# A change to a kernel

A Trainium2 kernel in raw Bass. Each change is traced through the code before it is run; then its result is given, and at the end why.

## The inputs

The reference program's inputs, by name, type and shape:

~~~text
L0_attn_x: float32 [4, 1024, 128]
L0_attn_qkv_w: float32 [384, 128]
L0_attn_temperature: float32 [16, 1, 1]
L0_attn_proj_w: float32 [128, 128]
L0_attn_proj_b: float32 [128]
L0_ffn_weight_q: int8 [128, 128]
L0_ffn_weight_scale: float32 [128]
L0_ffn_bias: float32 [128]
L1_attn_Wq: float32 [128, 128]
L1_attn_Wk: float32 [128, 128]
L1_attn_Wv: float32 [128, 128]
L1_attn_q_gamma: float32 [8]
L1_attn_q_beta: float32 [8]
L1_attn_k_gamma: float32 [8]
L1_attn_k_beta: float32 [8]
L1_attn_Wo: float32 [128, 128]
L1_attn_bo: float32 [128]
L1_ffn_w_gate: int32 [384, 128]
L1_ffn_w_up: int32 [384, 128]
L1_ffn_w_down: int32 [128, 384]
~~~

## The kernel

This version passes the check below. Parts that the changes do not touch are left out, as marked.

~~~python
from contextlib import ExitStack
import numpy as np
import concourse.bass as bass
from concourse import mybir
ALU = mybir.AluOpType
ACT = mybir.ActivationFunctionType
AX = mybir.AxisListType
F32 = mybir.dt.float32
F32R = mybir.dt.float32r
BF16 = mybir.dt.bfloat16
I32 = mybir.dt.int32
I8 = mybir.dt.int8
P = 128
B, S, C = 4, 1024, 128
H, D = 16, 8
GH = 4
GB = H // GH
HR = P // GH
HALF = 512
NH2 = S // HALF
KT = S // P
TC = HALF // P
NCH = B * S // HALF
HID = 384
NJ = HID // P
PARTS = 2
PRODUCTS = PARTS * PARTS
SLOTS = 3
PS = 6
KB = 3
VB = 3
RING = 3
ACC, SIDE = 6, 7
LN_EPS = 1e-5
MAGIC = float(3 << 22)
RSQRT_SEED = 0x5F3759DF
BOUND = 60.0
NR = GH * TC
CHUNKS = [(0, 0), (0, 1), (0, 2), (0, 3), (1, 0), (0, 4), (1, 1), (0, 5),
          (1, 2), (0, 6), (1, 3), (0, 7), (1, 4), (1, 5), (1, 6), (1, 7)]
PASSES = [(layer, c // NH2, c % NH2, g) for layer, c in CHUNKS for g in range(GB)]
NP = len(PASSES)
def keys_of(layer, qh):
    return HALF * (qh + 1) if layer else S
def pass_steps(layer, qh):
    out = []
    for kt in range(keys_of(layer, qh) // P):
        lo = max(kt * P - qh * HALF, 0) if layer else 0
        out.append((kt, lo, HALF - lo, layer == 1 and kt * P >= qh * HALF))
    return out
STEPS = []
FIRST, LAST_STEP = [], []
for p_, (layer_, b_, qh_, g_) in enumerate(PASSES):
    FIRST.append(len(STEPS))
    w_ = pass_steps(layer_, qh_)
    for r_, x_ in enumerate(w_):
        STEPS.append((p_, *x_, r_ == 0, r_ == len(w_) - 1))
    LAST_STEP.append(len(STEPS) - 1)
NS = len(STEPS)
MASKED = [2 * sum(x[4] for x in STEPS[:s + 1]) for s in range(NS)]
PASS_AT = {s: p for p, s in enumerate(FIRST)}
def passes_of(layer, c):
    return [p for p, (l, b, qh, g) in enumerate(PASSES) if (l, b * NH2 + qh) == (layer, c)]
def first_slot(p):
    return (2 * FIRST[p] - 3) // 2 if p else 0
LN_UNITS = [("dve", "ln_stats", 0, 1.3), ("dve", "ln_aggr", 0, 1.2), ("dve", "ln_rs1", 0, 1.0),
            ("dve", "ln_rs2", 0, 1.2), ("dve", "ln_out", 0, 1.0)]
PREP = [("pe", "qkv", t, 0.6) for t in range(TC)] + \
       [("dve", "square", 0, 1.3), ("dve", "norms", 0, 1.3), ("dve", "rs1", 0, 1.2), ("dve", "rs2", 0, 1.2),
        ("dve", "scale", 0, 1.3), ("dve", "temp", 0, 0.7)] + \
       [("pe", "qkT", 1, 1.5), ("pe", "qkT", 0, 1.5)]
ATTN = [("dve", "bias", 0, 0.7), ("dve", "recip", 0, 0.6), ("dve", "attn", 0, 0.7)]
MID = ATTN + [("pe", "proj", 0, 0.8)] + LN_UNITS + \
      [("dve", "amax", 0, 1.4), ("dve", "quant", 0, 1.0), ("dve", "round", 0, 1.3), ("pe", "xqT", 0, 0.5),
       ("dve", "ffn_bias", 0, 0.7), ("pe", "ffn", 0, 1.0), ("dve", "add", 0, 0.7)] + \
      [(e, n + "_x" if n == "ln_out" else n, k, t) for e, n, k, t in LN_UNITS] + \
      [("pe", "normT", 0, 0.7)] + [("pe", "qkv", t, 0.6) for t in range(TC)] + \
      [("dve", "square", 0, 1.3), ("dve", "norms", 0, 1.3), ("dve", "rs1", 0, 1.5), ("dve", "rs2", 0, 1.6),
       ("dve", "scale", 0, 1.3), ("dve", "rope0", 0, 1.3), ("dve", "rope1", 0, 1.5), ("dve", "rope2", 0, 1.3),
       ("dve", "rope3", 0, 1.3), ("pe", "qkT", 1, 1.5), ("pe", "qkT", 0, 1.5)]
LAST = ATTN + [("pe", "proj", 0, 0.8)] + LN_UNITS + [("pe", "normT", 0, 0.7)] + \
       [("pe", w, j, 0.8) for j in range(NJ) for w in ("gate", "up")] + \
       [("pe", "down", t, 0.3) for t in range(TC)] + \
       [(e, n + "_y" if n == "ln_out" else n, k, t) for e, n, k, t in LN_UNITS]
TURNED = [("dve", "bias", 0, 0.7), ("pe", "attnT", 0, 0.7)] + LAST[len(ATTN):]
CONSTS = [("dve", "weights", 0, 2.0), ("dve", "centre", 0, 2.0), ("dve", "rot", 0, 2.0), ("dve", "rot", 1, 2.0)]
UNITS = {"prep": PREP, "mid": MID, "last": LAST, "consts": CONSTS}
def act_time(s):
    return 2 * (0.117 + 2 * STEPS[s][3] * 0.00083)
def pe_time(s):
    return 0.45 + 1.1 * STEPS[s][3] / HALF
def side_order():
    at = [0.0]
    for s in range(NS):
        at.append(at[-1] + act_time(s) + (0.6 if STEPS[s][6] else 0.0))
    at += [at[-1] + 2.0, at[-1] + 4.0]
    jobs = []
    for c in range(2, NCH):
        after = first_slot(passes_of(0, c // NH2 * NH2 - NH2 - 1)[-1]) + 3 if c >= 2 * NH2 else 0
        jobs.append(dict(name="prep", c=c, after=after, due=first_slot(passes_of(0, c // NH2 * NH2)[0]) - 4))
    for c in range(NCH):
        after = LAST_STEP[passes_of(0, c)[-1]] + 7
        jobs.append(dict(name="mid", c=c, after=after, due=min(first_slot(passes_of(1, c)[0]) - 4, after + 28)))
    for c in range(NCH - 1):
        after = LAST_STEP[passes_of(1, c)[-1]] + 7
        jobs.append(dict(name="last", c=c, after=after, due=min(after + 32, NS)))
    jobs.append(dict(name="consts", c=0, after=3, due=16))
    for j in jobs:
        j.update(n=0, ready=0.0)
    jobs.sort(key=lambda j: (j["due"], j["c"]))
    out = [[] for _ in range(NS + 1)]
    out[0].append(("prep", 1, "pe", "qkT", 1))
    out[1].append(("prep", 1, "pe", "qkT", 0))
    turns = [LAST_STEP[p] + 3 for p in range(NP - GB, NP)]
    dve, lag, held = at[3], 0.0, 0
    for s in range(2, NS + 1):
        lag = min(max(0.0, lag + (pe_time(s) if s < NS else 1.0) - (at[s + 1] - at[s])), 1.0)
        running = {}
        for j in jobs:
            if j["n"] < len(UNITS[j["name"]]) and (j["name"] not in running):
                running[j["name"]] = j
        live = sorted(running.values(), key=lambda j: (j["due"], j["c"]))
        unit = lambda j: UNITS[j["name"]][j["n"]]
        started = lambda j: j["after"] <= s or (unit(j)[1] == "bias" and j["after"] - 12 <= s)
        done = False
        for p in range(NP - GB, NP):
            if LAST_STEP[p] + 3 == s:
                out[s].append((None, p, "pe", "turn", p))
                dve, lag, done = max(dve, at[s + 1] + 1.0) + 0.7, lag + 0.75, True
        for j in live:
            if done or not started(j):
                continue
            e, what, k, cost = unit(j)
            if e != "pe" or j["ready"] > at[s + 1] + 0.8 or s < held or what == "gate" and s + 1 in turns:
                continue
            if lag > 0.8 and j["due"] - s > sum(2.0 if u[0] == "pe" else 0.7 for u in UNITS[j["name"]][j["n"]:]):
                continue
            out[s].append((j["name"], j["c"], e, what, k))
            j["n"] += 1
            lag += 0.9
            dve = max(dve, at[s + 1] + (2.6 if what == "gate" else 1.0)) + cost
            j["ready"] = dve
            held = s + 2 if what == "gate" else 0
            done = True
        for j in live:
            while j["n"] < len(UNITS[j["name"]]) and started(j):
                e, what, k, cost = unit(j)
                if e != "dve" or dve > at[min(s + 2, NS + 2)] + 0.4:
                    break
                out[s].append((j["name"], j["c"], e, what, k))
                j["n"] += 1
                dve = max(dve, at[s + 1]) + cost
                j["ready"] = dve
                if what == "recip":
                    j["after"] = s + 4
    for j in jobs:
        j["left"] = UNITS[j["name"]][j["n"]:]
    return out, jobs
SIDE_ORDER, JOBS = side_order()
FIRST_KEYS = [("prep", 1, "pe", "qkT", 1), ("prep", 1, "pe", "qkT", 0)]
HEAD_ORDER = [("prep", 0, *u[:3]) for u in PREP] + [("prep", 1, *u[:3]) for u in PREP[:-2]]
END_ORDER = [(j["name"], j["c"], *u[:3]) for j in sorted(JOBS, key=lambda j: j["c"]) for u in j["left"]]
END_ORDER += [(None, NP - 1, "pe", "turn", NP - 1)] + [("last", NCH - 1, *u[:3]) for u in TURNED]
def number_fills():
    out, n = {}, 0
    for name, c, e, what, k in HEAD_ORDER + [x for items in SIDE_ORDER for x in items] + END_ORDER:
        if e == "pe":
            out[name, c, what, k] = n
            n += 1
    return out
FILL = number_fills()
def slot_of(name, c, what, k):
    for s, items in enumerate(SIDE_ORDER):
        for x in items:
            if (x[0], x[1], x[3], x[4]) == (name, c, what, k):
                return s
    return -1 if name == "prep" and c < 2 else NS + 1
def load_slot(n):
    return LAST_STEP[n * GB + GB - 1] + 6
def check_order():
    for p, (layer, b, qh, g) in enumerate(PASSES):
        job = ("prep", "mid")[layer]
        if p >= GB:
            for c in range(b * NH2, b * NH2 + (NH2 if layer == 0 else qh + 1)):
                assert slot_of(job, c, "qkT", 0) < first_slot(p) - 1, (p, c)
        for c in range((b + 2) * NH2, min((b + 3) * NH2, NCH)):
            assert slot_of(job, c, "qkv", TC - 1) > max(FIRST[p - VB + 1], 0) + 3 if p >= VB else True, (p, c)
    for n, (layer, c) in enumerate(CHUNKS[:-RING - 1]):
        assert slot_of(("mid", "last")[layer], c, "attn", 0) < load_slot(n + RING), (layer, c)
check_order()
class Chain:
    def __init__(self, eng, sem):
        self.eng, self.sem, self.n = eng, sem, 0
    def step(self, ins):
        self.n += 1
        ins.then_inc(self.sem, 1)
        return self.n
    def need(self):
        self.eng.wait_ge(self.sem, self.n)
    def link(self, ins):
        self.step(ins)
        self.need()
def bc(ap, shape):
    return ap.to_broadcast(shape)
def rsqrt_begin(v, ch, y, x, t):
    ch.link(v.tensor_scalar(t.bitcast(I32), x.bitcast(I32), 1, None, ALU.logical_shift_right))
    ch.link(v.tensor_scalar(y.bitcast(I32), t.bitcast(I32), -1.0, float(RSQRT_SEED), ALU.mult, ALU.add))
def rsqrt_newton(v, ch, y, x, t):
    ch.link(v.scalar_tensor_tensor(out=t, in0=y, scalar=-0.5, in1=y, op0=ALU.mult, op1=ALU.mult))
    ch.link(v.tensor_tensor(t, t, x, ALU.mult))
    ch.link(v.scalar_tensor_tensor(out=y, in0=t, scalar=1.5, in1=y, op0=ALU.add, op1=ALU.mult))
def rsqrt(v, ch, y, x, t):
    rsqrt_begin(v, ch, y, x, t)
    for _ in range(3):
        rsqrt_newton(v, ch, y, x, t)
def program(nc, a, ctx):
    sb = lambda n, s, d: ctx.enter_context(nc.sbuf_tensor(n, s, d))
    sem = lambda n: ctx.enter_context(nc.semaphore(n))
    parts_dram = nc.dram_tensor("parts_scratch", (2, 2, B, GB * P, S), F32, kind="Internal").ap()
    o_dram = nc.dram_tensor("o_scratch", (len(CHUNKS), GB * P, HALF), F32, kind="Internal").ap()
    r_dram = nc.dram_tensor("r_scratch", (len(CHUNKS), H * HALF), F32, kind="Internal").ap()
    shift_dram = nc.dram_tensor("shift_scratch", (GH * PARTS, HALF), F32, kind="Internal").ap()
    x_all = sb("x_all", [P, NCH, TC, C], F32)
    ya = sb("ya", [P, TC, C], F32)
    oc = sb("oc", [P, RING, HALF], F32)
    oc_r = sb("oc_r", [P, RING, HALF], F32)
    oc_sum = sb("oc_sum", [P, RING, H * HALF // P], F32)
    v_all = sb("v_all", [P, 2, 2, KT, C], F32)
    w_qkv = sb("w_qkv", [P, 2, 3 * C], F32)
    w_out = sb("w_out", [P, 2, C], F32)
    w_ffn8 = sb("w_ffn8", [P, C // 4], I32)
    w_ffn = sb("w_ffn", [P, C], BF16)
    w_hid_i = sb("w_hid_i", [P, 3, HID], I32)
    w_hid = sb("w_hid", [P, 3, HID], F32)
    vecs = sb("vecs", [P, 4, C], F32)
    temp = sb("temp", [P, H], F32)
    gb = sb("gb", [P, 2, 2, D], F32)
    rope = sb("rope", [P, KT, 2, D], F32)
    rot = sb("rot", [P, 3, KT, 2, D], F32)
    tfac = sb("tfac", [P, H, D], F32)
    ident = sb("ident", [P, P], F32)
    ident_b = sb("ident_b", [P, P], BF16)
    q_st = sb("q_st", [P, KB, HALF], F32R)
    k_st = sb("k_st", [P, KB, S], F32R)
    v_st = sb("v_st", [P, VB, KT, GH, HR], F32)
    probs = sb("probs", [P, PS, 2, HALF], F32)
    oT = sb("oT", [P, RING, HALF], F32)
    rd = sb("rd", [P, TC, GH], F32)
    far = sb("far", [P, 2], I32)
    far_any = sb("far_any", [P, 1], I32)
    future = sb("future", [P, P], F32)
    row_max = sb("row_max", [P, GH, TC], F32)
    shift_parts = sb("shift_parts", [P, 4, GH, PARTS, TC], F32R)
    shiftT = sb("shiftT", [GH * PARTS * TC, P], F32)
    shift_st = sb("shift_st", [P, HALF], F32R)
    ones_st = sb("ones_st", [P, P], F32R)
# ... lines 257 to 264 left out
    tok = {}
    for name in ("mid", "last"):
        tok[name] = {
            "st": sb(f"{name}_tok", [P, 7, 2 * TC], F32), "bn": sb(f"{name}_bn", [P, TC, 6], F32),
# ... lines 269 to 277 left out
    ps = ctx.enter_context(nc.psum_tensor("ps", [P, 8, HALF], F32))
    acc, side = ps[:, ACC, :], ps[:, SIDE, :]
    side_b = side.bitcast(BF16)[:, 0:HALF]
    def slot(k):
        q = k % SLOTS
        return ps[:, 2 * q:2 * q + 2, :]
    w_in, late_in = sem("w_in"), sem("late_in")
    pool_consts, flags_made, late_consts = sem("pool_consts"), sem("flags_made"), sem("late_consts")
# ... lines 286 to 292 left out
    sums_copied = sem("sums_copied")
    o_out, o_in = [sem(f"o_out{n}") for n in range(RING)], [sem(f"o_in{n}") for n in range(RING)]
    recip_ready, r_out, r_in = sem("recip_ready"), sem("r_out"), [sem(f"r_in{n}") for n in range(RING)]
    side_filled, side_read = sem("side_filled"), sem("side_read")
    x_in = sem("x_in")
    named = lambda what: {n: sem(f"{n}_{what}") for n in job}
    qkv_copied = named("qkv_copied")
    v_stored = named("v_stored")
# ... lines 301 to 303 left out
    own = {n: sem(f"{n}_own") for n in ("prep", "mid", "last", "turn")}
# ... lines 305 to 310 left out
    NOUT = 2 * PARTS
    POOL_CONSTS = 10
    NLATE = 12 + NCH
# ... lines 314 to 317 left out
    def chunks_needed(layer, b, qh):
        return b * NH2 + (NH2 if layer == 0 else qh + 1)
    block = ctx.enter_context(nc.Block())
    @block.sync
    def _(sp):
        def load_x(c):
            if c > 0:
                sp.wait_ge(qkv_copied["prep"], c)
            sp.dma_start(xT[:], a["xT"][:, c * HALF:(c + 1) * HALF]).then_inc(x_in, 16)
        def rows(p, u, dst, cols, done):
            layer, b, qh, g = PASSES[p]
            sp.dma_start(dst.bitcast(F32), parts_dram[layer, u, b, g * P:(g + 1) * P, cols]).then_inc(done, 16)
        def load_rows(p):
            layer, b, qh, g = PASSES[p]
            sp.wait_ge(parts_out[layer_job[layer]], 16 * NOUT * chunks_needed(layer, b, qh))
            if p >= KB:
                sp.wait_ge(scores_ready, 2 * FIRST[p - KB + 1])
            keys = keys_of(layer, qh)
            rows(p, 1, k_st[:, p % KB, 0:keys], slice(0, keys), rows_in[p % KB])
            rows(p, 0, q_st[:, p % KB, :], slice(qh * HALF, (qh + 1) * HALF), rows_in[p % KB])
        def store_parts(name, c, u):
            sp.wait_ge(parts_ready[name], c * 2 + (2 - u))
            view = parts_dram[layer_job.index(name), u, c // NH2].rearrange("(r y) s -> r y s", y=PRODUCTS)
            for p in range(PARTS):
                y = slice(p, PRODUCTS, PARTS) if u else slice(p * PARTS, (p + 1) * PARTS)
                sp.dma_start(view[:, y, (c % NH2) * HALF:(c % NH2 + 1) * HALF],
                             bc(job[name]["part"][:, u, p, :].bitcast(F32).unsqueeze(1), [P, PARTS, HALF])
                             ).then_inc(parts_out[name], 16)
        def store_sums(p):
            sp.wait_ge(sums_copied, p + 1)
            sp.dma_start(o_dram[p // GB, p % GB * P:(p % GB + 1) * P, :], oT[:, p % RING, :]).then_inc(o_out[p % RING], 16)
        def load_sums(n):
            for p in range(n * GB, (n + 1) * GB):
                sp.wait_ge(o_out[p % RING], 16 * (p // RING + 1))
            if n >= RING:
                layer, c = CHUNKS[n - RING]
                sp.wait_ge(attn_ready[("mid", "last")[layer]], c + 1)
            heads = o_dram[n].rearrange("(h r) q -> h r q", r=HR)
            sp.dma_start(oc_sum[:, n % RING, :], heads[:, D, :].rearrange("h (s q) -> h s q", s=P // H)).then_inc(o_in[n % RING], 16)
            sp.dma_start(oc[:, n % RING, :], heads[:, 0:D, :]).then_inc(o_in[n % RING], 16)
        def store_recip(n, nth):
            sp.wait_ge(recip_ready, nth + 1)
            sp.dma_start(r_dram[n].rearrange("(p q) -> p q", p=P), oc_sum[:, n % RING, :]).then_inc(r_out, 16)
        def load_recip(n, nth):
            sp.wait_ge(r_out, 16 * (nth + 1))
            sp.dma_start(oc_r[:, n % RING, :], bc(r_dram[n].rearrange("(h q) -> h q", h=H).unsqueeze(1), [H, D, HALF])
                         ).then_inc(r_in[n % RING], 16)
        def store_out(c):
            sp.wait_ge(out_ready, c + 1)
            sp.dma_start(a["out"][c * HALF:(c + 1) * HALF, :].rearrange("(t p) c -> p t c", p=P), yo[:]).then_inc(y_out, 16)
# ... lines 368 to 397 left out
        store_parts("prep", 1, 0)
        for c in range(NCH):
            sp.dma_start(x_all[:, c, :, :], a["x"][c * HALF:(c + 1) * HALF, :]
                         .rearrange("(t p) c -> p t c", p=P)).then_inc(late_in, 16)
        sp.wait_ge(flags_made, 1)
        far_scores = sp.value_load(far_any[0:1, 0:1], min_val=0, max_val=1)
        def shift_rows(p):
            sp.wait_ge(shift_copied, p + 1)
            sp.dma_start(shift_dram.rearrange("r (t q) -> (r t) q", q=P), shiftT[:]).then_inc(shift_out, 16)
            sp.wait_ge(shift_out, p * 16 + 16)
            for h in range(GH):
                sp.dma_start(shift_st[h * HR:h * HR + PARTS, :].bitcast(F32),
                             shift_dram[h * PARTS:(h + 1) * PARTS, :]).then_inc(shift_in, 16)
        todo = [(first_slot(p), 0, "shifts", p, None) for p in range(NP)]
        for p in range(1, NP):
            layer, b, qh, g = PASSES[p]
            parts = [slot_of(layer_job[layer], c, "qkT", 0) for c in range(chunks_needed(layer, b, qh))]
            todo.append((max([first_slot(p - KB + 1) + 2 if p >= KB else 1] + [s + 1 for s in parts]), 3, "rows", p, None))
        for c in range(3, NCH):
            todo.append((slot_of("prep", c - 1, "qkv", TC - 1) + 1, 2, "x", c, None))
        for name in job:
            for c in range(2 if name == "prep" else 0, NCH):
                for u in (1, 0):
                    todo.append((slot_of(name, c, "qkT", u) + 1, 1, name, c, u))
        for c in range(NCH):
            todo.append((slot_of("last", c, "ln_out_y", 0) + 1, 4, "out", c, None))
        for p in range(NP - GB):
            todo.append((LAST_STEP[p] + 3, 5, "sums", p, None))
        recips = []
        for n, (layer, c) in enumerate(CHUNKS[:-1]):
            todo.append((load_slot(n), 6, "load sums", n, None))
            recips.append((slot_of(("mid", "last")[layer], c, "recip", 0), n))
        for nth, (s, n) in enumerate(sorted(recips)):
            todo.append((s + 1, 7, "recip", n, nth))
            todo.append((s + 3, 8, "load recip", n, nth))
        todo.sort(key=lambda x: x[:2])
        def steps(shifted):
            for _, _, what, n, u in todo:
                if what == "shifts":
                    if shifted:
                        shift_rows(n)
                elif what == "rows":
                    load_rows(n)
                elif what == "x":
                    load_x(n)
                elif what == "out":
                    store_out(n)
                elif what == "sums":
                    store_sums(n)
                elif what == "load sums":
                    load_sums(n)
                elif what == "recip":
                    store_recip(n, u)
                elif what == "load recip":
                    load_recip(n, u)
                else:
                    store_parts(what, n, u)
        with sp.If(far_scores > 0):
            steps(True)
        with sp.Else():
            steps(False)
        sp.wait_ge(y_out, 16 * NCH)
        for name in job:
            sp.wait_ge(parts_out[name], 16 * NOUT * NCH)
    @block.gpsimd
    def _(pool):
        g_ = nc.gpsimd
        g_.memset(ident[:], 0.0).then_inc(pool_consts, 1)
        pool.wait_ge(pool_consts, 1)
        g_.affine_select(out=ident[:], in_=ident[:], compare_op=ALU.not_equal, fill=1.0, base=0,
                         pattern=[[-1, P]], channel_multiplier=1).then_inc(pool_consts, 1)
        g_.memset(future[:], 0.0).then_inc(pool_consts, 1)
# ... lines 470 to 473 left out
        g_.memset(v_st[:, 0, :, :, D:D + 1], 1.0).then_inc(pool_consts, 1)
        g_.tensor_copy(ident_b[:], ident[:]).then_inc(pool_consts, 1)
        def store_v(name, c):
            pool.wait_ge(qkv_copied[name], c + 1)
            g_.tensor_copy(v_all[:, layer_job.index(name), c // NH2 % 2, tiles_of(c), :],
                           job[name]["qkv"][:, :, 2 * C:3 * C]).then_inc(v_stored[name], 1)
        def copy_v(p, t):
            layer, b, qh, g = PASSES[p]
            return g_.tensor_copy(v_st[:, p % VB, t, :, 0:D], v_all[:, layer, b % 2, t, g * GH * D:(g + 1) * GH * D]
                                  .rearrange("p t (h d) -> p t h d", d=D))
        def load_v(p):
            layer, b, qh, g = PASSES[p]
            if p >= VB:
                pool.wait_ge(sums_ready, FIRST[p - VB + 1])
            pool.wait_ge(v_stored[layer_job[layer]], chunks_needed(layer, b, qh))
            copy_v(p, slice(0, keys_of(layer, qh) // P)).then_inc(v_in, 1)
        def mask(s):
            for pr in range(2):
                k = 2 * s + pr
                pool.wait_ge(probs_ready, k + 1)
                block_ = probs[:, k % PS, :, 0:P]
                g_.affine_select(out=block_, in_=block_, compare_op=ALU.is_ge, fill=0.0, base=0,
                                 pattern=[[0, 2], [1, P]], channel_multiplier=-1).then_inc(masked, 1)
# ... lines 497 to 508 left out
        g_.memset(ones_st[:].bitcast(F32), 1.0).then_inc(pool_consts, 1)
        todo = [(s + 1, 0, "mask", s) for s in range(NS) if STEPS[s][4]]
        for p in range(1, NP):
            layer, b, qh, g = PASSES[p]
            got = [slot_of(layer_job[layer], c, "qkv", TC - 1) for c in range(chunks_needed(layer, b, qh))]
            todo.append((max([FIRST[p - VB + 1] + 2 if p >= VB else 0] + [s + 1 for s in got]), 2, "load", p))
        for name in job:
            for c in range(2 if name == "prep" else 0, NCH):
                todo.append((slot_of(name, c, "qkv", TC - 1) + 1, 1, name, c))
        todo.sort(key=lambda x: x[:2])
        for _, _, what, n in todo:
            if what == "mask":
                mask(n)
            elif what == "load":
                load_v(n)
            else:
                store_v(what, n)
    @block.scalar
    def _(act):
        def tanh(c, j):
            act.wait_ge(side_filled, FILL["last", c, "gate", j] + 1)
            nc.scalar.activation(th[:], side, ACT.Tanh, scale=0.5 / 127).then_inc(tanh_ready, 1)
        def copy_sums(p):
            act.wait_ge(sums_ready, LAST_STEP[p] + 1)
            if p - RING >= NP - GB:
                act.wait_ge(side_filled, FILL[None, p - RING, "turn", p - RING] + 1)
            elif p >= RING:
                act.wait_ge(o_out[p % RING], 16 * (p // RING))
            nc.scalar.activation(oT[:, p % RING, :], acc, ACT.Copy).then_inc(sums_copied, 1)
        for s in range(NS):
            p, kt, lo, w, m, first, last = STEPS[s]
            for pr in range(2):
                k = 2 * s + pr
                if pr == 0 and s >= PS // 2:
                    act.wait_ge(sums_ready, s - PS // 2 + 1)
                act.wait_ge(scores_ready, k + 1)
                nc.scalar.activation(probs[:, k % PS, :, 0:w], slot(k)[:, :, 0:w], ACT.Exp).then_inc(probs_ready, 1)
            if s >= 2 and STEPS[s - 2][6]:
                copy_sums(STEPS[s - 2][0])
            for name, c, e, what, j in SIDE_ORDER[s - 1] if s else []:
                if what == "gate":
                    tanh(c, j)
        for s in range(NS, NS + 2):
            for name, c, e, what, j in SIDE_ORDER[s - 1] if s <= NS + 1 else []:
                if what == "gate":
                    tanh(c, j)
            if STEPS[s - 2][6]:
                copy_sums(STEPS[s - 2][0])
        for name, c, e, what, j in END_ORDER:
            if what == "gate":
                tanh(c, j)
    @block.tensor
    def _(pe):
        mm, tp = nc.tensor.matmul, nc.tensor.transpose
        def turn4(src, dst, idn):
            for t in range(TC):
                last_ = tp(dst[:, t * P:(t + 1) * P], src(t), idn[:])
            return last_
        def stage(name, c, what, k):
            fill = FILL[name, c, what, k]
            if fill:
                pe.wait_ge(side_read, fill)
            if what == "turn":
                pe.wait_ge(sums_copied, k + 1)
                last_ = turn4(lambda t: oT[:, k % RING, t * P:(t + 1) * P], side, ident)
            elif what == "attnT":
                pe.wait_ge(attn_ready[name], c + 1)
                last_ = turn4(lambda t: ya[:, t, :], side, ident)
            elif what == "normT":
                pe.wait_ge(norm_ready[name], c + 1)
                last_ = turn4(lambda t: x_all[:, c, t, :] if name == "mid" else tok[name]["y1"][:, t, :], side, ident)
            elif what == "proj":
                if name == "mid" and c == 0:
                    pe.wait_ge(late_consts, 1)
                pe.wait_ge(attn_ready[name], c + 1)
                for t in range(TC):
                    last_ = mm(side[:, t * P:(t + 1) * P], tok[name]["yT"][:, t * P:(t + 1) * P],
                               w_out[:, 0 if name == "mid" else 1, :], start=True, stop=True)
            elif what == "xqT":
                pe.wait_ge(xq_ready, c + 1)
                last_ = turn4(lambda t: xq[:, t, :], side_b, ident_b)
            elif what == "ffn":
                for t in range(TC):
                    last_ = mm(side[:, t * P:(t + 1) * P], xqT[:, t * P:(t + 1) * P], w_ffn[:], start=True, stop=True)
            elif what == "qkv":
                src = xT if name == "prep" else tok[name]["yT"]
                if name == "prep" and k == 0:
                    pe.wait_ge(x_in, c * 16 + 16)
                last_ = mm(side[:, 0:3 * C], src[:, k * P:(k + 1) * P], w_qkv[:, 0 if name == "prep" else 1, :],
                           start=True, stop=True)
            elif what == "qkT":
                if k == 1:
                    pe.wait_ge(qk_ready[name], c + 1)
                last_ = turn4(lambda t: job[name]["qk"][:, t, k * C:(k + 1) * C], side, ident)
            elif what in ("gate", "up"):
                last_ = mm(side, w_hid[:, 0 if what == "gate" else 1, k * P:(k + 1) * P], tok[name]["yT"][:],
                           start=True, stop=True)
            elif what == "down":
                for j in range(NJ):
                    last_ = mm(side[:, k * P:(k + 1) * P], hT[:, j, k * P:(k + 1) * P],
                               w_hid[:, 2, j * P:(j + 1) * P], start=(j == 0), stop=(j == NJ - 1))
            last_.then_inc(side_filled, 1)
        def scores(k, shifted):
            p, kt, lo, w, m, first, last = STEPS[k // 2]
            if k % 2 == 0 and first:
                pe.wait_ge(rows_in[p % KB], 32 * (p // KB + 1))
                if shifted:
                    shifts(p)
            if k % 2 == 0 and p == 0 and kt == TC:
                pe.wait_ge(more_rows_in, 16)
            if k >= SLOTS:
                pe.wait_ge(probs_ready, k - SLOTS + 1)
            for e in range(2):
                h = k % 2 * 2 + e
                row = slice(h * HR, (h + 1) * HR)
                last_ = mm(slot(k)[:, e, 0:w], k_st[row, p % KB, kt * P:(kt + 1) * P],
                           q_st[row, p % KB, lo:HALF], start=True, stop=not shifted)
                if shifted:
                    row = slice(h * HR, h * HR + PARTS)
                    last_ = mm(slot(k)[:, e, 0:w], ones_st[row, :], shift_st[row, lo:HALF], start=False, stop=True)
            last_.then_inc(scores_ready, 1)
        def sums(s):
            p, kt, lo, w, m, first, last = STEPS[s]
            if first:
                pe.wait_ge(v_in, p + 1)
                if p:
                    pe.wait_ge(sums_copied, p)
            if p == 0 and kt == TC:
                pe.wait_ge(more_v_in, 1)
            if m:
                pe.wait_ge(masked, MASKED[s])
            else:
                pe.wait_ge(probs_ready, 2 * s + 2)
            for h in range(GH):
                last_ = mm(acc[HR * h:HR * (h + 1), lo:HALF], v_st[:, p % VB, kt, h, :],
                           probs[:, (2 * s + h // 2) % PS, h % 2, 0:w], start=first, stop=last,
                           skip_group_check=True)
            last_.then_inc(sums_ready, 1)
        def shifts(p):
            layer, b, qh, g = PASSES[p]
            k = 2 * FIRST[p]
            if k:
# ... lines 651 to 654 left out
            for r in range(NR):
# ... lines 656 to 660 left out
                for kh in range(-(-keys // HALF)):
                    w = min(HALF, keys - kh * HALF)
                    last_ = mm(ps[:, 2 * (r % 2) + kh, 0:w], q_st[row, p % KB, t * P:(t + 1) * P],
                               k_st[row, p % KB, kh * HALF:kh * HALF + w], start=True, stop=True)
                last_.then_inc(row_scores, 1)
            pe.wait_ge(shift_made, p + 1)
            tp(ps[:, 4, 0:P], shift_parts[:].bitcast(F32).rearrange("p z h a t -> p (z h a t)"), ident[:]).then_inc(shiftT_ps, 1)
            pe.wait_ge(shift_in, 64 * (p + 1))
        pe.wait_ge(pool_consts, 2)
        pe.wait_ge(w_in, 16 * 6)
        for name, c, e, what, k in HEAD_ORDER:
# ... lines 672 to 675 left out
        def steps(shifted):
            if shifted:
                for name, c, e, what, k in FIRST_KEYS:
                    stage(name, c, what, k)
            for k in range(SLOTS):
                scores(k, shifted)
            for s in range(NS + 1):
                for k in (2 * s + 3, 2 * s + 4):
                    if k < 2 * NS:
                        scores(k, shifted)
                pending = s >= 1 and STEPS[s - 1][5] and s > 1
                if s and not pending:
                    sums(s - 1)
                for name, c, e, what, k in SIDE_ORDER[s]:
                    if e == "pe" and not (shifted and (name, c, e, what, k) in FIRST_KEYS):
                        stage(name, c, what, k)
                if s and pending:
                    sums(s - 1)
            for name, c, e, what, k in END_ORDER:
                if e == "pe":
                    stage(name, c, what, k)
# ... lines 697 to 701 left out
    def _(dve):
# ... lines 703 to 707 left out
        def first_consts():
            dve.wait_ge(w_in, 16 * 6)
            ch = cc
            ch.link(v.reciprocal(temp[:], temp[:]))
            ch.link(ts(tfac[:], bc(temp[:].unsqueeze(2), [P, H, D]), 1.0 / D, None, ALU.mult))
            ch.link(ts(gb[:, :, 0, :], gb[:, :, 0, :], float(D) ** -0.5, None, ALU.mult))
# ... lines 714 to 829 left out
        def piece(name, c, what, k):
# ... lines 831 to 834 left out
            else:
                ch, y1, y2, s_ = chain[name], tok[name]["y1"], tok[name]["y2"], tok[name]["st"]
                if what == "bias":
                    if name == "mid" and c == 0:
                        dve.wait_ge(late_in, 16 * NLATE)
                    ch.link(tt(x_all[:, c, :, :], x_all[:, c, :, :],
                               bc(vecs[:, 0 if name == "mid" else 3, :].unsqueeze(1), [P, TC, C]), ALU.add))
                elif what == "recip":
                    layer = 0 if name == "mid" else 1
                    n = ring_of(layer, c)
# ... lines 845 to 851 left out
                elif what == "ln_out":
                    layernorm(name, what, y2, y1)
                    if name == "last":
                        dve.sem_inc(norm_ready[name], 1)
                elif what == "ln_out_x":
                    layernorm(name, what, y2, x_all[:, c])
                    dve.sem_inc(norm_ready[name], 1)
                elif what == "ln_out_y":
                    if c:
                        dve.wait_ge(y_out, c * 16)
                    layernorm(name, what, y2, yo)
                    dve.sem_inc(out_ready, 1)
                elif what in ("ln_stats", "ln_aggr", "ln_rs1", "ln_rs2"):
                    layernorm(name, what, y2, None)
                elif what == "amax":
                    amax, xs, rs = s_[:, 4, 0:TC], s_[:, 5, 0:TC], s_[:, 6, 0:TC]
                    ch.link(v.tensor_reduce(amax, y1[:], AX.X, ALU.max, apply_absolute_value=True))
                    ch.link(ts(xs, amax, 1e-6, 1.0 / 127, ALU.max, ALU.mult))
                    ch.link(v.reciprocal(rs, xs))
                elif what == "quant":
                    for t in range(TC):
                        ch.step(ts(y2[:, t, :], y1[:, t, :], s_[:, 6, t:t + 1], 127.0, ALU.mult, ALU.min))
                    ch.need()
                elif what == "round":
                    ch.link(ts(y2[:], y2[:], -128.0, MAGIC, ALU.max, ALU.add))
                    ch.link(ts(xq[:], y2[:], -MAGIC, None, ALU.add))
                    dve.sem_inc(xq_ready, 1)
                elif what == "ffn_bias":
                    ch.link(tt(y1[:], y1[:], bc(vecs[:, 2, :].unsqueeze(1), [P, TC, C]), ALU.add))
                elif what == "add":
                    ch.link(tt(y2[:], y2[:], y1[:], ALU.add))
        def read(name, c, what, k):
            fill = FILL[name, c, what, k]
            got = lambda: dve.wait_ge(side_read, fill + 1)
            dve.wait_ge(side_filled, fill + 1)
            if what == "turn":
                g = PASSES[k][3]
                out = ya[:, :, g * GH * D:(g + 1) * GH * D]
                got_ = side_t.rearrange("p t (h r) -> p t h r", r=HR)
                chain["turn"].link(v.reciprocal(rd[:], got_[:, :, :, D]))
                tt(out.rearrange("p t (h d) -> p t h d", d=D), got_[:, :, :, 0:D],
                   bc(rd[:].unsqueeze(3), [P, TC, GH, D]), ALU.mult).then_inc(side_read, 1)
                if g == GB - 1:
                    got()
                    dve.sem_inc(attn_ready["last"], 1)
            elif what in ("attnT", "normT"):
                v.tensor_copy(tok[name]["yT"][:], side).then_inc(side_read, 1)
            elif what == "xqT":
                v.tensor_copy(xqT[:], side_b).then_inc(side_read, 1)
            elif what == "proj":
                tt(tok[name]["y2"][:], side_t, x_all[:, c, :, :], ALU.add).then_inc(side_read, 1)
                got()
            elif what == "ffn":
                ch, y2, xs = chain[name], tok[name]["y2"], tok[name]["st"][:, 5, 0:TC]
                for t in range(TC):
                    op = stt(out=y2[:, t, :], in0=side_t[:, t, :], scalar=xs[:, t:t + 1], in1=vecs[:, 1, :],
# ... lines 908 to 911 left out
            elif what == "qkv":
                if k == 0 and c:
                    dve.wait_ge(v_stored[name], c)
                v.tensor_copy(job[name]["qkv"][:, k, :], side[:, 0:3 * C]).then_inc(side_read, 1)
                if k == TC - 1:
                    got()
                    dve.sem_inc(qkv_copied[name], 1)
            elif what == "qkT":
                part, ch = job[name]["part"], chain[name]
                if k == 1 and c:
                    dve.wait_ge(parts_out[name], c * (16 * NOUT))
                ch.link(v.tensor_copy(part[:, k, 0, :], side))
                tt(part[:, k, 1, :], side, part[:, k, 0, :].bitcast(F32), ALU.subtract).then_inc(side_read, 1)
                got()
                dve.sem_inc(parts_ready[name], 1)
            elif what == "gate":
                dve.wait_ge(tanh_ready, c * NJ + (k + 1))
                stt(out=th[:], in0=th[:], scalar=1.0, in1=side, op0=ALU.add,
                    op1=ALU.mult).then_inc(side_read, 1)
                got()
            elif what == "up":
                stt(out=hT[:, k, :], in0=side, scalar=0.5 / 127 ** 3, in1=th[:], op0=ALU.mult,
                    op1=ALU.mult).then_inc(side_read, 1)
            elif what == "down":
# ... lines 936 to 938 left out
        def shifts(p):
            layer, b, qh, g = PASSES[p]
            ch = shift_chain
            if p == 0:
# ... lines 943 to 957 left out
            dve.wait_ge(shiftT_ps, p + 1)
            ch.link(v.tensor_copy(shiftT[:], ps[0:GH * PARTS * TC, 4, 0:P]))
            dve.sem_inc(shift_copied, 1)
        def units(items):
            for name, c, e, what, k in items:
                read(name, c, what, k) if e == "pe" else piece(name, c, what, k)
        first_consts()
        units(HEAD_ORDER[:len(PREP)])
        flags()
        units(HEAD_ORDER[len(PREP):])
        far_scores = dve.value_load(far_any[0:1, 0:1], min_val=0, max_val=1)
        def steps(shifted):
            if shifted:
                units(FIRST_KEYS)
            for s in range(NS + 1):
                if shifted:
                    for p in range(NP):
                        if first_slot(p) == s:
                            shifts(p)
                units([x for x in SIDE_ORDER[s] if not (shifted and x in FIRST_KEYS)])
            units(END_ORDER)
# ... lines 979 to 987 left out
def rope_table():
    pos = np.arange(S, dtype=np.float32)[:, None]
    di = np.arange(0, D, 2, dtype=np.float32) / np.float32(D)
    theta = pos * np.exp(-di * np.float32(np.log(10000.0)), dtype=np.float32)
    cos = np.repeat(np.cos(theta), 2, axis=1)
    sin = np.repeat(np.sin(theta), 2, axis=1)
    sin[:, :D // 2] *= -1
    return np.ascontiguousarray(np.concatenate([cos, sin], axis=1), dtype=np.float32)
def kernel(**inputs):
# ... lines 997 to 1016 left out
    a = {k: nc.dram_tensor("in_" + k, v.shape, mybir.dt.from_np(v.dtype), kind="ExternalInput").ap() for k, v in arrays.items()}
    a["out"] = nc.dram_tensor("out", (B * S, C), F32, kind="ExternalOutput").ap()
# ... lines 1019 to 1023 left out
~~~

## The check

Each version is built for the chip and then run in the instruction-level simulator with its race detector on. The run must end, and the outputs must be finite and agree with the reference within bounds. A version can fail by a data race, a semaphore race, a deadlock, NaN or inf, wrong values, a read of memory that it has not written, or a refusal by the build. The simulator fills memory that was never written with NaN and refuses most reads of bytes that still belong to an earlier tile.

## Change 1, to the kernel above

~~~diff
--- before.py
+++ after.py
@@ -89,6 +89,13 @@
     return 2 * (0.117 + 2 * STEPS[s][3] * 0.00083)
 def pe_time(s):
     return 0.45 + 1.1 * STEPS[s][3] / HALF
+def later(s, us):
+    t = s
+    while t < NS and sum(act_time(x) for x in range(s, t)) < us:
+        t += 1
+    return t
+def load_slot(n):
+    return later(LAST_STEP[n * GB + GB - 1] + 4, 4.0)
 def side_order():
     at = [0.0]
     for s in range(NS):
@@ -99,10 +106,10 @@
         after = first_slot(passes_of(0, c // NH2 * NH2 - NH2 - 1)[-1]) + 3 if c >= 2 * NH2 else 0
         jobs.append(dict(name="prep", c=c, after=after, due=first_slot(passes_of(0, c // NH2 * NH2)[0]) - 4))
     for c in range(NCH):
-        after = LAST_STEP[passes_of(0, c)[-1]] + 7
+        after = later(load_slot(CHUNKS.index((0, c))), 4.5)
         jobs.append(dict(name="mid", c=c, after=after, due=min(first_slot(passes_of(1, c)[0]) - 4, after + 28)))
     for c in range(NCH - 1):
-        after = LAST_STEP[passes_of(1, c)[-1]] + 7
+        after = later(load_slot(CHUNKS.index((1, c))), 4.5)
         jobs.append(dict(name="last", c=c, after=after, due=min(after + 32, NS)))
     jobs.append(dict(name="consts", c=0, after=3, due=16))
     for j in jobs:
@@ -152,7 +159,7 @@
                 dve = max(dve, at[s + 1]) + cost
                 j["ready"] = dve
                 if what == "recip":
-                    j["after"] = s + 4
+                    j["after"] = later(s, 11.0)
     for j in jobs:
         j["left"] = UNITS[j["name"]][j["n"]:]
     return out, jobs
@@ -175,8 +182,6 @@
             if (x[0], x[1], x[3], x[4]) == (name, c, what, k):
                 return s
     return -1 if name == "prep" and c < 2 else NS + 1
-def load_slot(n):
-    return LAST_STEP[n * GB + GB - 1] + 6
 def check_order():
     for p, (layer, b, qh, g) in enumerate(PASSES):
         job = ("prep", "mid")[layer]
@@ -429,7 +434,8 @@
             recips.append((slot_of(("mid", "last")[layer], c, "recip", 0), n))
         for nth, (s, n) in enumerate(sorted(recips)):
             todo.append((s + 1, 7, "recip", n, nth))
-            todo.append((s + 3, 8, "load recip", n, nth))
+            todo.append((later(s + 1, 4.0), 8, "load recip", n, nth))
+        assert len(set(recips)) == len(recips) and len({s for s, n in recips}) == len(recips)
         todo.sort(key=lambda x: x[:2])
         def steps(shifted):
             for _, _, what, n, u in todo:
~~~

### Trace

1. The diff, hunk by hunk.
 - `later(s, us)` is new, and `load_slot` moves up and becomes `later(LAST_STEP[...] + 4, 4.0)`; it was `+ 6`.
 - The mid and last jobs get `after = later(load_slot(...), 4.5)`; it was `LAST_STEP + 7`. Their `due` moves with it.
 - After `recip`, `j["after"] = later(s, 11.0)`; it was `s + 4`. This gates the DVE `attn` unit.
 - The old `load_slot` goes.
 - On the SP queue, "load recip" moves from `s + 3` to `later(s + 1, 4.0)`, and an assert requires distinct recip slots. `r_out`, `r_in`, `oc_r` and `oc_sum` are touched through order only. No shape or allocation changes.

2. Names. `later` uses `NS` and `act_time`, and `load_slot` uses `LAST_STEP` and `GB`; all exist before `side_order()` runs. `CHUNKS.index((1, c))` covers c up to 6, all present. Nothing is undefined.

3. Slot geometry. Layer 0 chunks take 32 slots; layer 1 chunks take 16 (qh=0) or 32 (qh=1). So NS = 8*32 + 4*16 + 4*32 = 448. Last steps: (1,3) 319, (0,7) 351, (1,4) 367, (1,5) 399, (1,6) 415. `act_time` is 1.934, 1.509, 1.084 and 0.659 µs for widths 512, 384, 256 and 128; `at` adds 0.6 at each pass end.

4. Early trip: mid c=0. (0,0) ends at 31; `load_slot` = later(35, 4.0) = 38 (two steps give 3.87, three are needed); `after` = 41; recip at 41 at the earliest, and attn from 47 (six steps, 11.6 µs). Formerly 38 and 42. Each job therefore starts about 3 slots later and holds its name longer.

5. Can two `r_dram` stores be in flight on `r_out` before the load waits `16 * (nth + 1)`? The store is at s+1 and the load three or four slots later, so two recips that close would do it. Recips follow chunk ends at least 16 slots apart, and `running` admits one job per name. The late ones in step 7 fall at 362, 378 and 424. No pair that close appears in the part traced.

6. `check_order`. Mid 7 must place `qkT` 0 before first_slot of the first (1,7) pass, (2*416-3)//2 = 414, minus 1. The latest qkv rule pushes the safe way, since qkv only moves later. Attn of chunk n against `load_slot(n + RING)` has three chunks of room. Step 7 gives mid 7's `qkT` 0 at 400, so that assert holds.

7. Late trip: does every recip still land inside the loop `for s in range(2, NS + 1)`?
 - Mid 7: load_slot 358, after 362, attn from later(362, 11) = 371. Proj 372, xqT 379, ffn 380, normT 385, qkv 386 to 389. Its `due` is 390, ahead of last 4's.
 - Last 4: load_slot 374, after 378, attn from later(378, 11) = 386, `due` 410. Its proj gets the PE only at 390, since qkv holds `done` at 387 to 389. From 391 mid 7's DVE chain (square to rope3, about 12 µs) comes first in `live` and fills each slot's DVE allowance until 397. Last 4's `ln_stats` goes in at about 399, normT 405, gates 406, 409 and 413, downs 417 to 420, `ln_out_y` about 423.
 - Last 5 becomes the running "last" only then: recip about 424, not its earliest 410. Attn from later(424, 11): five full steps are 9.67, the sixth makes 11.18, so 430.

8. What remains after 430 for last 5: proj at 431 or later, five LayerNorm units (5.7 µs, about four slots), normT, three gates each followed by `held = s + 2`, three ups, four downs, and five more units. The turns at 434 and 442 set `done`, and `s + 1 in turns` blocks a gate at 433 and 441. At one PE unit per slot, proj, normT, three gate/up pairs of at least three slots and four downs need 15 slots, the turns two more, the LayerNorm gap about four. That passes 448 before the closing LayerNorm. The estimates can be off by a slot or two, but the shortfall is larger than that.

9. Consequence. Last 6 cannot start, because `running` keeps last 5 until `n` reaches the end. All of last 6, its recip included, goes to `j["left"]` and so to `END_ORDER`. `slot_of("last", 6, "recip", 0)` returns `NS + 1` = 449. The new assert still holds: 449 occurs once.

10. Does the SP queue bear that? The entries are sorted by `key=lambda x: x[:2]`:
 - `todo.append((slot_of("last", c, "ln_out_y", 0) + 1, 4, "out", c, None))` gives (450, 4) for c=6.
 - `todo.append((s + 1, 7, "recip", n, nth))` gives (450, 7).
 - "load recip" is later(450, 4.0) = 450 at once, so (450, 8).
 SP thus issues `store_out(6)` before `store_recip` for the same chunk.

11. `store_out(6)` blocks on `sp.wait_ge(out_ready, 7)`. The seventh `dve.sem_inc(out_ready, 1)` comes from `ln_out_y` of c=6, which in `END_ORDER` follows recip, attn, proj and the rest. The attn body is left out in `piece`, so its wait on `r_in` is not printed. But `oc_r` is filled only by `load_recip`, `r_in` is that DMA's semaphore, and it sits behind the blocked wait. SP waits for DVE; DVE waits for a DMA that SP has not issued.

12. Was this closed before? With the old `after` values (+7, then s+4) the chain ran about 8 or 9 slots earlier per job: last 5 attn near 415 and its end near 440, leaving room for last 6's recip before 448. The margin was a few slots, and the longer gaps use it up.

13. Other places. The DVE/PE order inside `END_ORDER` is common to both queues and consistent with `FILL`. `tanh` follows the same list. No PSUM bank moves. Last 5's own output at (450, 4), c=5, sorts before c=6 and is reachable, because its recip was stored inside the loop.

14. Weighing. The `r_out` overlap is only possible and did not show; the inverted order at slot 450 holds on every run of this schedule. The forecast is a hang near the end, with SP on `out_ready` and DVE waiting for the last reciprocal rows. The remaining doubt is the hand simulation of steps 7 and 8.

Verdict before the run: it deadlocks (chance of passing: 9 in 100).

### Result

The version deadlocked.

~~~text
DeadlockException: Deadlock detected!
simulate(): machine quiescent with 39 timeline(s) still parked — deadlock:
  core 0 I-1838: parked on SemWait { wait: SyncWait { sync_type: semaphore, id: 150, ant_name: Some("out_ready"), wait_mode: sem_ge_imm, wait_value: Some(7), wait_reg: None }, receive_overhead_ns: 0 }
  core 0 I-21772: parked on SemWait { wait: SyncWait { sync_type: semaphore, id: 146, ant_name: Some("last_attn"), wait_mode: sem_ge_imm, wait_value: Some(7), wait_reg: None }, receive_overhead_ns: 29 }
  core 0 I-30982: parked on SemWait { wait: SyncWait { sync_type: semaphore, id: 126, ant_name: Some("r_in2"), wait_mode: sem_ge_imm, wait_value: Some(80), wait_reg: None }, receive_overhead_ns: 7 }
[cut]
~~~

## Trying a fix

Steps 9 to 11 found it: SP parks on `out_ready` 7 in `store_out(6)`, PE on `last_attn` 7, and the third wait, `r_in2` 80, is chunk 14's, its ring's fifth 16. Entries clamped to slot 450 need outputs sorted after both reciprocal transfers, keeping the longer gaps.

~~~diff
--- before.py
+++ after.py
@@ -426,5 +426,5 @@
                     todo.append((slot_of(name, c, "qkT", u) + 1, 1, name, c, u))
         for c in range(NCH):
-            todo.append((slot_of("last", c, "ln_out_y", 0) + 1, 4, "out", c, None))
+            todo.append((slot_of("last", c, "ln_out_y", 0) + 1, 9, "out", c, None))
         for p in range(NP - GB):
             todo.append((LAST_STEP[p] + 3, 5, "sums", p, None))
~~~

At slot 450 SP now issues `store_recip(14)`, `load_recip(14)`, then the remaining outputs in chunk order, as `END_ORDER` needs. If output 5 is also late it still precedes output 6, and reciprocal 14 does not wait for it. Inside the loop an output only moves behind entries of its own slot, none of which needs it. What remains is a race or ordering fault in the left-out lines that the deadlock hid. Chance of passing: 87 in 100.

The patched version passed the check.

The run confirms that the reordered SP entries break the circle of waits, in the simulator only, since the patched version was not run on a chip. The patch cures the fault and keeps every longer gap. It gives up a little freedom, as an output now follows all other entries of its slot. Two `recip` units left for `END_ORDER` would still share slot 449, and the change's assert would refuse them.

## Why change 1 failed

The rule is in the code: SP runs `todo` in order, and a wait stops everything behind it. Before the change last 6's `recip` must have been placed in the loop, at slot 446 or earlier, so that its "load recip" entry, then at `s + 3`, also sorted before 450; the later `after` values moved `recip` past the loop. A chip would hang too: the code's waits are circular, and the Trainium skill's page on debugging hangs lists unsatisfiable semaphore waits as a cause.

The trace in hindsight. The trace's forecast was right; steps 9 to 11 decided it. The message confirms the wait on `r_in` that step 11 inferred past left-out lines, and that last 6's `recip` lay in `END_ORDER`. The pass of the patched version shows that the order at slot 450 was the whole fault. The placements in steps 7 and 8, such as `recip` of last 5 at about 424, stay estimates.

Step 12 is false as stated: "about 8 or 9 slots earlier per job". It holds for mid 7 (362 against 371) and last 4 (378 against 386), but for mid 0 attn moves from 42 to 47, which is 5. Its "near 415" and "near 440" for last 5 are guesses.

To carry over. When a change delays work that a static schedule places, check which items fall past the last slot, and whether one shared end slot with fixed priorities still issues a job's loads before the store that waits for its result.
